# A change to a kernel

A Trainium2 kernel in raw Bass. Each change is traced through the code before it is run; then its result is given, and at the end why.

## The inputs

From the reference program:

~~~python
kernel_name = 'mk_vit_tower_d2_tok_img768_r4_2e6e39'
~~~

The reference program's inputs, by name, type and shape:

~~~text
x: float32 [32, 128, 192, 1]
L0_tok_dw_w: float32 [192, 1, 7, 1]
L0_tok_pw_w: float32 [192, 192]
L0_tok_pw_b: float32 [192]
L0_tok_ln_g: float32 [192]
L0_tok_ln_b: float32 [192]
L0_attn_e: float32 [2, 512, 192]
L0_attn_p: float32 [2, 512, 192]
L0_attn_ln_w: float32 [192]
L0_attn_W_qk: float32 [12, 192]
L0_attn_W_o: float32 [192, 2304]
L0_attn_wte: float32 [50257, 192]
L0_ffn_moe0_W1: float32 [192, 768]
L0_ffn_moe0_b1: float32 [768]
L0_ffn_moe0_W2: float32 [768, 192]
L0_ffn_moe0_b2: float32 [192]
L0_ffn_A1_W: float32 [5, 192, 768]
L0_ffn_A1_b: float32 [5, 768]
L0_ffn_A2_W: float32 [5, 768, 192]
L0_ffn_A2_b: float32 [5, 192]
L0_ffn_G_W: float32 [6, 192, 2]
L0_ffn_mids: int32 [64]
L1_attn_W_qkv: float32 [12, 16, 48]
L1_attn_b_qkv: float32 [12, 48]
L1_attn_W_out: float32 [192, 192]
L1_attn_b_out: float32 [192]
L1_ffn_in_weight: float32 [768, 192]
L1_ffn_in_bias: float32 [768]
L1_ffn_out_weight: float32 [768, 192]
~~~

## The kernel

This version passes the check below. Parts that the changes do not touch are left out, as marked.

~~~python
from contextlib import ExitStack
import concourse.bass as bass
from concourse import mybir
F32 = mybir.dt.float32
F32R = mybir.dt.float32r
ALU = mybir.AluOpType
ACT = mybir.ActivationFunctionType
AX = mybir.AxisListType
B, L, D = 32, 128, 192
DC = D // 2
TAPS, HALO = 7, 3
QUAD = 4
# ... lines 13 to 16 left out
HG = 4
BANK = 512
GW = H * D
VOCAB = 50257
WR = 8
NACC = 2
WPIECE = VOCAB // (L * WR)
WTAIL = VOCAB - WPIECE * L * WR
# ... lines 25 to 31 stand in the diff
        for lo, hi, at in parts:
            sp.dma_start(keep["raw1"][at:at + hi - lo, i, :], io[f"{name}_w1"][lo:hi]).then_inc(loaded, 16)
            n += 1
# ... lines 35 to 41 stand in the diff
def mixing_phase(nc, io, keep):
    with ExitStack() as ctx:
        def sb(name, shape, dt=F32):
            return ctx.enter_context(nc.sbuf_tensor(name, shape, dt))
        def psum(name, shape, dt=F32):
            return ctx.enter_context(nc.psum_tensor(name, shape, dt))
        def sem(name):
            return ctx.enter_context(nc.semaphore(name))
        h, ident, nhalf, identr = keep["h"], keep["ident"], keep["nhalf"], keep["identr"]
# ... lines 51 to 70 left out
        xn = [sb(f"xn{q}", [L, 2 * L]) for q in range(2)]
        xs_hi = [sb(f"xs_hi{q}", [L, 2, L], F32R) for q in range(2)]
        xs_lo = [sb(f"xs_lo{q}", [L, 2, L], F32R) for q in range(2)]
# ... lines 74 to 88 left out
        ring = [psum(f"ring{i}", [L, BANK]) for i in range(3)]
        y_ps = psum("y_ps", [L, BANK])
        o_ps = psum("o_ps", [L, BANK])
        s_ps = psum("s_ps", [L, 3, BANK])
# ... lines 93 to 104 left out
        w_hi = sem("w_hi")
        w_lo = sem("w_lo")
# ... lines 107 to 120 left out
        xs_hi_ready = sem("xs_hi_ready")
        xs_lo_ready = sem("xs_lo_ready")
# ... lines 123 to 160 left out
        def conv_part(run, c):
            lo, hi = conv_images(run)
            at = lo % QUAD
            return conv[lo // QUAD % 2][0:DC, c, at:at + hi - lo, :]
        G_BANK = (1, 2, 0, 1, 2)
        ODD = 2 * BANK + 256
        G_COLS = ((0, BANK), (ODD, ODD + BANK), (BANK, 2 * BANK), (ODD + BANK, GW), (2 * BANK, ODD))
        HI, LO, ENDS = 0, 1, 2
        @block.sync
        def _(sp):
# ... lines 171 to 175 left out
            sp.dma_start(ident[:], io["ident"]).then_inc(first_in, 16)
# ... lines 177 to 180 left out
            for at, heads in HALF_HEADS:
                for i, lo in enumerate(heads):
                    sp.dma_start(wqk[at:at + 64, 1, HG * i:HG * i + HG],
                                 io["w_qk"][L:D, lo:lo + HG]).then_inc(first_in, 16)
# ... lines 185 to 188 left out
            for i, parts in enumerate(WO_ROWS):
                for lo, hi, at in parts:
                    sp.dma_start(raw[i][at:at + hi - lo], wo_v[lo:hi]).then_inc(w_in, 16)
# ... lines 192 to 194 left out
            sp.dma_start(keep["b2"][:], io["ffn0_b2"].to_broadcast([L, D])).then_inc(ff_in, 16)
            load_feed_forward(sp, io, keep, "ffn0", ff_in)
            sp.wait_ge(tail_in, 16)
            sp.wait_ge(ff_in, 16 * (FF_LOADS + 1))
# ... lines 199 to 246 left out
        def _(dve):
            def convolve(run, lo, hi):
                first, last = conv_images(run)
                for i in range(lo, hi):
                    t, c = 1 + i // 2, i % 2
                    dst = conv_part(run, c)
# ... lines 253 to 256 left out
                    nc.vector.scalar_tensor_tensor(dst, x_pad[:, c, first:last, t:t + L], taps[:, c, t:t + 1], dst,
# ... lines 258 to 265 left out
            def ln1_b(k, q):
                dve.wait_ge(ln1_rstd, k + 1)
                nc.vector.scalar_tensor_tensor(ytmp[:], y_ps[:, 0:D], mv1[:, q, 0:1], ln_g[:], ALU.subtract,
# ... lines 269 to 280 left out
            def ln2_b(k, q):
                dve.wait_ge(ln2_rstd, k + 1)
                nc.vector.scalar_tensor_tensor(hc[:, q], h[:, k, :], mv2[:, q, 0:1], ln_w[:], ALU.subtract,
                                               ALU.mult).then_inc(hc_ready, 1)
            def low_part(k, q):
                dve.wait_ge(xs_hi_ready, k + 1)
                nc.vector.tensor_tensor(xs_lo[q][:].rearrange("p c l -> p (c l)"), o_ps[:, 0:2 * L],
                                        f32(xs_hi[q][:]).rearrange("p c l -> p (c l)"), ALU.subtract).then_inc(xs_lo_ready, 1)
# ... lines 289 to 307 left out
            def step(k, q, ahead2, ahead1, back1, back2):
# ... lines 309 to 315 left out
                if ahead1:
                    low_part(k + 1, 1 - q)
# ... lines 318 to 335 left out
            nc.vector.tensor_copy(identr[:], ident[:]).then_inc(identr_ready, 1)
# ... lines 337 to 351 left out
            low_part(0, 0)
# ... lines 353 to 357 left out
            dve.wait_ge(w_hi, 1)
            nc.vector.tensor_tensor(w3[:, LO, :], raw[0], f32(w3[:, HI, :]), ALU.subtract).then_inc(w_lo, 1)
            dve.wait_ge(w_hi, 2)
            for rows, cols in ((slice(64, 128), slice(0, ODD)), (slice(0, 64), slice(ODD, GW))):
                nc.vector.tensor_tensor(w3[rows, ENDS, cols], raw[1][rows, cols], f32(w3[rows, ENDS, cols]),
                                        ALU.subtract).then_inc(w_lo, 1)
# ... lines 364 to 369 left out
            def add_fix(images):
                lo, hi = images
                nc.vector.tensor_tensor(h[:, lo:hi, :], h[:, lo:hi, :], fix[:, None, :].to_broadcast([L, hi - lo, D]),
# ... lines 373 to 402 left out
        def _(act):
# ... lines 404 to 406 left out
            def high_part(k, q):
                act.wait_ge(hc_ready, k + 1)
                nc.scalar.activation(xn[q][:, 0:D], hc[:, q], ACT.Identity, scale=rstd2[:, q:q + 1]).then_inc(xn_ready, 1)
                nc.scalar.activation(xn[q][:, D:2 * L], hc[:, q, L:D], ACT.Identity,
                                     scale=rstd2[:, q:q + 1]).then_inc(xn_ready, 1)
            def take_xt(k, q):
                act.wait_ge(xt_in_bank, k + 1)
                nc.scalar.activation(xt[q][:].rearrange("p c l -> p (c l)"), o_ps[:, 0:2 * L],
                                     ACT.Copy).then_inc(xt_ready, 1)
                nc.scalar.activation(xs_hi[q][:].rearrange("p c l -> p (c l)"), o_ps[:, 0:2 * L],
                                     ACT.Copy).then_inc(xs_hi_ready, 1)
            def take_probs_t(k):
                for j in range(3):
                    act.wait_ge(pt_in_bank, k * 3 + (j + 1))
                    nc.scalar.activation(probs_t[:, HG * j:HG * j + HG, :].rearrange("p h l -> p (h l)"), ring[j][:],
                                         ACT.Copy).then_inc(bank_free[j], 1)
            def exps(k, q, j):
                act.wait_ge(nmax_ready, 3 * k + j + 1)
                for i in range(HG * j, HG * j + HG):
                    ins = nc.scalar.activation(probs[:, q, i, :], s_ps[:, j, L * (i % HG):L * (i % HG) + L],
                                               ACT.Exp, bias=nmax[:, q, i:i + 1], scale=-1.0,
                                               accum_out=rsum[:, q, i:i + 1])
                ins.then_inc(exp_ready, 1)
            def take_g(k, q, j):
                lo, hi = G_COLS[j]
                act.wait_ge(g_in_bank, k * 5 + (j + 1))
                nc.scalar.activation(g[q][:, lo:hi], ring[G_BANK[j]][:, 0:hi - lo],
                                     ACT.Copy).then_inc(bank_free[G_BANK[j]], 1)
            def tap0(run):
                lo, hi = conv_images(run)
                for c in range(2):
                    nc.scalar.activation(conv_part(run, c), x_pad[:, c, lo:hi, 0:L], ACT.Identity,
                                         scale=taps[:, c, 0:1]).then_inc(tap0_ready, 1)
            def step(k, q, ahead2, ahead1, back1):
# ... lines 441 to 452 left out
                if ahead2:
                    high_part(k + 2, q)
# ... lines 455 to 465 left out
            high_part(0, 0)
# ... lines 467 to 469 left out
            nc.scalar.activation(w3[:, HI, :], raw[0], ACT.Copy).then_inc(w_hi, 1)
            nc.scalar.activation(w3[:, ENDS, :], raw[1], ACT.Copy).then_inc(w_hi, 1)
            high_part(1, 1)
            act.wait_ge(quad1_in, 32)
            tap0(2)
            act.wait_ge(w_lo, 3)
# ... lines 476 to 479 left out
        def _(pe):
# ... lines 481 to 488 left out
            def wait_bank(i, n):
                if not (isinstance(n, int) and n <= 0):
                    pe.wait_ge(bank_free[i], n)
            def transpose_xn(k, q, back2):
# ... lines 493 to 495 left out
                for c in range(2):
                    ins = nc.tensor.transpose(o_ps[:, L * c:L * c + L], xn[q][:, L * c:L * c + L], ident[:])
                ins.then_inc(xt_in_bank, 1)
            HALF = ((0, 0), (64, 0), (0, HG))
            LATE, EARLY = slice(64, 128), slice(0, 64)
            def score_block(j, part, x, y, start):
                rows, queries, lo, keys = ((EARLY, LATE, 2, L), (LATE, LATE, 0, L), (EARLY, EARLY, 0, 64),
                                           (LATE, EARLY, 2, 64))[part]
                dst = s_ps[rows, j, :].rearrange("p (h l) -> p h l", h=HG)
                return nc.tensor.matmul(dst[:, lo:lo + 2, 0:keys], x[:, queries], y[:, lo:lo + 2, 0:keys], start=start,
                                        stop=not start, skip_group_check=True)
            def scores(k, q):
# ... lines 508 to 516 left out
                for banks in ((0, 1), (2,)):
                    for part in range(4):
                        for j in banks:
                            at, lo = HALF[j]
                            ins = score_block(j, part, xt[q][at:at + 64, 1, :], ys_half[at:at + 64, lo:lo + HG, :], False)
                            if part == 3:
                                ins.then_inc(s_ready, 1)
            def transpose_probs(k, q, used):
                pe.wait_ge(probs_ready, k + 1)
                for j in range(3):
                    wait_bank(j, used[j])
                    for i in range(HG):
                        ins = nc.tensor.transpose(ring[j][:, L * i:L * i + L], probs[:, q, HG * j + i, :], ident[:])
                    ins.then_inc(pt_in_bank, 1)
            def open_bank(q, j, used):
                lo, hi = G_COLS[j]
                at = 64 * (j % 2)
                wait_bank(G_BANK[j], used)
                nc.tensor.matmul(ring[G_BANK[j]][:, 0:hi - lo], xs_lo[q][at:at + 64, 1, :], w3[at:at + 64, ENDS, lo:hi],
                                 start=True, stop=False)
            def fill_bank(q, j):
                lo, hi = G_COLS[j]
                dst = ring[G_BANK[j]][:, 0:hi - lo]
                nc.tensor.matmul(dst, xs_hi[q][:, 0, :], w3[:, HI, lo:hi], start=False, stop=False)
                nc.tensor.matmul(dst, xs_hi[q][:, 0, :], w3[:, LO, lo:hi], start=False, stop=False)
                nc.tensor.matmul(dst, xs_lo[q][:, 0, :], w3[:, HI, lo:hi], start=False, stop=False)
                nc.tensor.matmul(dst, xs_hi[q][:, 1, :], w3[:, ENDS, lo:hi], start=False, stop=True).then_inc(g_in_bank, 1)
            def value_products(k, q, used):
                pe.wait_ge(xs_lo_ready, k + 1)
# ... lines 546 to 555 left out
            def attend(k, q):
                for j in (0, 1, 4, 5, 8, 9):
                    nc.tensor.matmul(o_ps[:, 0:D], probs_t[:, j, :], g[q][:, D * j:D * j + D], start=(j == 0),
                                     stop=False, skip_group_check=True)
                for j in (2, 3, 6, 7, 10, 11):
                    for rows, queries in ((EARLY, LATE), (LATE, EARLY)):
                        ins = nc.tensor.matmul(o_ps[rows, 0:D], probs_t[:, j, queries], g[q][:, D * j:D * j + D],
                                               start=False, stop=(j == H - 1), skip_group_check=True)
                ins.then_inc(pv_ready, 1)
            def step(k, q, ahead2, ahead1):
                b0, b1, b2 = (2 * k - 1, 3 * k - 1, 3 * k - 1) if k > 0 else (0, 0, 0)
                n = 1 if k > 0 else 0
                scores(k, q)
                if k > 0:
                    transpose_probs(k - 1, 1 - q, (b0, b1, b2))
# ... lines 571 to 574 left out
                if k == 0:
                    pe.wait_ge(w_lo, 3)
                value_products(k, q, (b0 + n, b1 + n, b2 + n))
                if k > 0:
                    if ahead1:
                        pe.wait_ge(xs_lo_ready, k + 2)
# ... lines 581 to 597 left out
            for i, (lo, hi) in enumerate(((0, 128), (64, 192), (128, 192))):
                nc.tensor.matmul(y_ps[0:hi - lo, i:i + 1], wte_sum[:, lo:hi], share[:], start=True, stop=False,
                                 skip_group_check=True)
                ins = nc.tensor.matmul(y_ps[0:hi - lo, i:i + 1], wte_tail[:, lo:hi], share[0:WTAIL], start=False,
                                       stop=True, skip_group_check=True)
# ... lines 603 to 618 left out
PAIR = 2
NPAIR = B // PAIR
NCLS = 6
# ... lines 622 to 629 left out
def store_class_tokens(sp, h, res, lo, hi, stored):
    for i in range(NCLS):
        q, t = i // 2, i % 2
        sp.dma_start(h[i:i + 1, lo:hi, :], res[B * q + lo:B * q + hi, t, :]).then_inc(stored, 16)
def feed_forward_phase(nc, io, keep, layer):
    with ExitStack() as ctx:
        def sb(name, shape, dt=F32):
            return ctx.enter_context(nc.sbuf_tensor(f"{name}_f{layer}", shape, dt))
        def psum(name, shape, dt=F32):
            return ctx.enter_context(nc.psum_tensor(f"{name}_f{layer}", shape, dt))
        def sem(name):
            return ctx.enter_context(nc.semaphore(f"{name}_f{layer}"))
        h, ident, nhalf, identr = keep["h"], keep["ident"], keep["nhalf"], keep["identr"]
# ... lines 643 to 651 stand in the diff
        stats = sb("stats", [L, PAIR, 6])
        mv = sb("mv", [L, 2, PAIR, 2])
        rstd = sb("rstd", [L, 2, PAIR])
        if first:
            b2, att = keep["b2"], keep["att"]
            Q, R = 3, 3 * B
# ... lines 658 to 662 left out
            hid_q = sb("hid_q", [128, HJ, 2, R])
            hid_t = sb("hid_t", [128, HJ, 2, R])
            lg = sb("lg", [R, 2, 2])
            gm = sb("gm", [R, 2])
            ge = sb("ge", [R, 2, 2])
            gate = sb("gate", [R, 2, 2])
            part = sb("part", [R, 2, D])
            part2 = sb("part2", [R, 2, D])
            res = keep["cls_res"]
        x_ps = [psum(f"x_ps{i}", [128, BANK]) for i in range(PAIR)]
        hid_ps = [psum(f"hid_ps{i}", [128, BANK]) for i in range(3)]
        out_ps = psum("out_ps", [L, PAIR, BANK])
        if first:
            cls_ps = psum("cls_ps", [128, BANK])
            xt_ps, lg_ps = cls_ps[0:DC, 0:4 * R], cls_ps[0:R, 4 * R:4 * R + 4 * NCLS]
            half_ps = cls_ps[0:R, 0:2 * D]
        stats_ready = sem("stats_ready")
# ... lines 680 to 689 stand in the diff
        g_lo = sem("g_lo")
        out_ready = sem("out_ready")
        half_added = sem("half_added")
        h_added = sem("h_added")
        stored = sem("stored")
        ATT_LOADS = 4
        cls = keep["cls"] if first else None
# ... lines 697 to 703 stand in the diff
            att_in = sem("att_in")
            c_step = sem("c_step")
            c_var_ready = sem("c_var_ready")
            c_rstd_ready = sem("c_rstd_ready")
            c_xf_ready = sem("c_xf_ready")
# ... lines 709 to 728 left out
        def _(sp):
            if first:
# ... lines 731 to 750 left out
                store_class_tokens(sp, h, res, 0, BREAK * PAIR, res_stored)
                sp.wait_ge(res_stored, 16 * NCLS)
            else:
                out_v = io["out"].rearrange("b l d -> l b d")
                with sp.Fori(0, NPAIR) as u:
                    sp.wait_ge(h_added, u + 1)
                    sp.dma_start(out_v[:, bass.ds(u * PAIR, PAIR), :], h[:, bass.ds(u * PAIR, PAIR), :]).then_inc(stored, 16)
                sp.wait_ge(stored, 16 * NPAIR)
        @block.gpsimd
        def _(pool):
            def rstd_of(u, q):
                pool.wait_ge(stats_ready, u + 1)
                nc.gpsimd.tensor_tensor(rstd[:, q, :], mv[:, q, :, 1], nhalf[:].to_broadcast([L, PAIR]),
                                        ALU.pow).then_inc(rstd_ready, 1)
            def add_b2(u):
                pool.wait_ge(xf_ready, u * PAIR + PAIR)
                pair = bass.ds(u * PAIR, PAIR) if not isinstance(u, int) else slice(u * PAIR, u * PAIR + PAIR)
                nc.gpsimd.tensor_tensor(h[:, pair, :], h[:, pair, :], b2[:, None, :].to_broadcast([L, PAIR, D]),
# ... lines 769 to 792 left out
        def _(dve):
            def normalise(u, q):
                for i in range(PAIR):
                    nc.vector.bn_stats(stats[:, i], h[:, u * PAIR + i, :])
                    dve.drain()
                    ins = nc.vector.bn_aggr(mv[:, q, i], stats[:, i])
                ins.then_inc(stats_step, 1)
                dve.wait_ge(stats_step, u + 1)
                nc.vector.tensor_scalar(mv[:, q, :, 1], mv[:, q, :, 1], EPS_LN, None, ALU.add).then_inc(stats_ready, 1)
# ... lines 802 to 819 stand in the diff
                nc.vector.tensor_tensor(gl[q][:, c], gf[:, c], f32(gh[q][:, c]), ALU.subtract).then_inc(g_lo, 1)
            def add_to_h(u):
                if first:
                    dve.wait_ge(b2_added, u + 1)
                dve.wait_ge(out_ready, u + 1)
                hp = h[:, bass.ds(u * PAIR, PAIR), :] if not isinstance(u, int) else h[:, u * PAIR:u * PAIR + PAIR, :]
# ... lines 826 to 838 left out
            def class_norm():
                dve.wait_ge(c_rstd_ready, 1)
                for t in range(2):
                    nc.vector.tensor_scalar(c_xf[:, t, :], cls["tok"][:, t, :], c_mv[:, t, 0:1], c_rstd[:, t:t + 1],
                                            ALU.subtract, ALU.mult).then_inc(c_xf_ready, 1)
            def class_logits():
                dve.wait_ge(lg_in_bank, 1)
                for t in range(2):
                    for q in range(Q):
                        rows, i = slice(B * q, B * q + B), 2 * q + t
                        at = 2 * NCLS * t + 2 * i
                        ins = nc.vector.tensor_copy(lg[rows, t, :], lg_ps[rows, at:at + 2])
                        ins.then_inc(lg_taken, 1)
            def class_shift():
                dve.wait_ge(lg_taken, 2 * Q)
                small(nc.vector.tensor_reduce(gm[:], lg[:], AX.X, ALU.max))
                nc.vector.tensor_tensor(lg[:], lg[:], gm[:, :, None].to_broadcast([R, 2, 2]),
                                        ALU.subtract).then_inc(lg_shifted, 1)
# ... lines 857 to 884 left out
                    if t == 0:
                        small(ins)
                ins.then_inc(res_ready, 1)
            def step(u, q, ahead4, ahead3, ahead2, ahead1, back1):
# ... lines 889 to 903 stand in the diff
            normalise(0, 0)
# ... lines 905 to 927 stand in the diff
                dve.wait_ge(tok_in, 16 * NCLS)
            step(0, 0, True, True, True, True, False)
            if first:
                class_statistics()
# ... lines 932 to 944 left out
                if first and u == LOW_AT:
                    class_low()
                if first and u == HIGH_AT:
                    class_high()
# ... lines 949 to 957 stand in the diff
                    act.wait_ge(g_lo, u * 3 + (i - 2))
                for c in (2 * i, 2 * i + 1):
                    ins = nc.scalar.activation(gf[:, c, :], hid_ps[i][:, T2 * (c % 2):T2 * (c % 2) + T2], ACT.Gelu,
                                               bias=b1[:, c:c + 1])
                ins.then_inc(gelu_ready, 1)
                c = slice(2 * i, 2 * i + 2)
                act.wait_ge(gelu_ready, u * 3 + (i + 1))
                nc.scalar.activation(gh[q][:, c], gf[:, c], ACT.Copy).then_inc(g_hi, 1)
            def class_exp():
                act.wait_ge(lg_shifted, 1)
                nc.scalar.activation(ge[:], lg[:], ACT.Exp).then_inc(exp_ready, 1)
            def class_gelu(i):
                e, half = i // 2, i % 2
                n = 2 * B if e < Q else R
                act.wait_ge(c_hid_in_bank, i + 1)
                for j in range(3):
                    f = 3 * half + j
                    src = cls_ps[:, n * j:n * j + n]
                    if e < Q:
                        src = src.rearrange("p (t b) -> p t b", t=2)
                        dst = hid_q[:, f, :, B * e:B * e + B]
                    else:
                        dst = hid_t[:, f, e - Q, :]
                    ins = nc.scalar.activation(dst, src, ACT.Gelu, bias=cls["a1b"][:, e, f:f + 1])
                ins.then_inc(c_gelu_ready, 1)
            def step(u, q, ahead3, ahead1):
                unit = 2 * (u - UNIT0)
                units = first and 0 <= unit < 2 * NEXP
                if first and 0 <= unit - 2 < 2 * NEXP:
                    class_gelu(unit - 1)
                if ahead1:
# ... lines 989 to 995 stand in the diff
                    class_gelu(unit)
                if ahead1:
                    gelu(u + 1, 1 - q, 2)
# ... lines 999 to 1013 stand in the diff
            for u in range(2, NPAIR):
                step(u, u % 2, u + 3 < NPAIR, u + 1 < NPAIR)
# ... lines 1016 to 1043 stand in the diff
                    pe.wait_ge(h_added, u)
                for i in range(PAIR):
                    t = slice(L * i, L * i + L)
                    for c in range(HJ):
                        nc.tensor.matmul(out_ps[:, i, 0:2 * D], gh[q][:, c, t], w2[:, c].rearrange("f s d -> f (s d)"),
                                         start=(c == 0), stop=False, skip_group_check=True)
                pe.wait_ge(g_lo, u * 3 + 3)
                for i in range(PAIR):
                    t = slice(L * i, L * i + L)
                    for c in range(HJ):
                        ins = nc.tensor.matmul(out_ps[:, i, 0:D], gl[q][:, c, t], w2[:, c, 0, :], start=False,
                                               stop=(c == HJ - 1), skip_group_check=True)
                ins.then_inc(out_ready, 1)
            def transpose_classes():
                pe.wait_ge(c_xf_ready, 2)
                for t in range(2):
                    for c in range(2):
                        at = (2 * c + t) * R
                        ins = nc.tensor.transpose(xt_ps[:, at:at + R], c_xf[:, t, DC * c:DC * c + DC], ident[0:R, 0:R])
# ... lines 1063 to 1093 left out
            def class_low():
                pe.wait_ge(a2_in, 16 * NEXP)
                pe.wait_ge(c_gelu_ready, 2 * NEXP)
                for t in range(2):
                    for j in range(HJ):
                        for q in range(Q):
                            rows = slice(B * q, B * q + B)
                            ins = nc.tensor.matmul(half_ps[rows, D * t:D * t + D], hid_t[:, j, t, rows],
                                                   cls["a2"][:, q, j, :], start=(j == 0), stop=(j == HJ - 1),
                                                   skip_group_check=True)
                ins.then_inc(low_in_bank, 1)
            def class_high():
                pe.wait_ge(low_taken, 1)
                for t in range(2):
                    for j in range(HJ):
                        ins = nc.tensor.matmul(half_ps[:, D * t:D * t + D], hid_q[:, j, t, :], cls["a2"][:, Q + t, j, :],
                                               start=(j == 0), stop=(j == HJ - 1))
                ins.then_inc(high_in_bank, 1)
            def step(u, q, ahead2, ahead1):
# ... lines 1113 to 1124 left out
                if first and 0 <= unit < 2 * NEXP:
                    class_hidden(unit + 1)
                if first and u == LOW_AT:
                    class_low()
                if first and u == HIGH_AT:
# ... lines 1130 to 1143 stand in the diff
                step(u, u % 2, u + 2 < NPAIR, u + 1 < NPAIR)
def attention_phase(nc, io, keep):
    with ExitStack() as ctx:
        def sb(name, shape, dt=F32):
            return ctx.enter_context(nc.sbuf_tensor(f"{name}_a", shape, dt))
        def psum(name, shape, dt=F32):
            return ctx.enter_context(nc.psum_tensor(f"{name}_a", shape, dt))
        def sem(name):
            return ctx.enter_context(nc.semaphore(f"{name}_a"))
        h, ident, nhalf = keep["h"], keep["ident"], keep["nhalf"]
        att = keep["att"]
        raw1, raw2, w1, w2 = keep["raw1"], keep["raw2"], keep["w1"], keep["w2"]
# ... lines 1156 to 1158 left out
        mv = sb("mv", [L, 2, 2])
        rstd = sb("rstd", [L, 2])
# ... lines 1161 to 1168 left out
        on = [sb(f"on{q}", [L, H, 32]) for q in range(2)]
        ot = [sb(f"ot{q}", [128, GR, L]) for q in range(2)]
        aqk = sb("aqk", [128, GR, 128])
        mvo = sb("mvo", [128, GR, D])
        bank = psum("bank", [128, 8, BANK])
        O, X, Q, ON, NEG, OT, Y = range(7)
        def groups(b):
            return bank[:, b, 0:GL].rearrange("m (g l) -> m g l", g=GR)
        set_up = sem("set_up")
        ff_in = sem("ff_in")
        w1_hi = sem("w1_hi")
        w2_hi = sem("w2_hi")
        cls_stored = sem("cls_stored")
        STORED = B - 4 * PAIR
        aggr_step = sem("aggr_step")
        var_ready = sem("var_ready")
        rstd_ready = sem("rstd_ready")
        xp_ready = sem("xp_ready")
        x_in_bank = sem("x_in_bank")
# ... lines 1188 to 1212 left out
        def _(sp):
            store_class_tokens(sp, h, keep["cls_res"], STORED, B, cls_stored)
            load_feed_forward(sp, io, keep, "ffn1", ff_in)
            sp.wait_ge(cls_stored, 16 * NCLS)
            sp.wait_ge(ff_in, 16 * FF_LOADS)
        @block.gpsimd
        def _(pool):
            def rstd_of(k):
                pool.wait_ge(var_ready, k + 1)
                nc.gpsimd.tensor_tensor(rstd[:, k % 2:k % 2 + 1], mv[:, k % 2, 1:2], nhalf[:],
                                        ALU.pow).then_inc(rstd_ready, 1)
# ... lines 1224 to 1226 left out
                nc.gpsimd.memset(xp[i][:, :, :, ONE], 1.0).then_inc(set_up, 1)
            for q in range(2):
                nc.gpsimd.memset(on[q][:], 0.0).then_inc(set_up, 1)
            nc.gpsimd.memset(nmax[:], 0.0).then_inc(set_up, 1)
            for k in range(B):
# ... lines 1232 to 1240 stand in the diff
        @block.vector
        def _(dve):
            def row_max(k):
                dve.wait_ge(s_ready, k + 1)
                for p in range(ROWS):
                    nc.vector.tensor_reduce(nmax[:, :, p, ONE], groups(p), AX.X, ALU.max,
                                            negate=True).then_inc(nmax_ready, 1)
            def add_to_h(k):
                dve.wait_ge(y_in_bank, k + 1)
                nc.vector.tensor_tensor(h[:, k, :], bank[:, Y, 0:D], h[:, k, :], ALU.add).then_inc(h_added, 1)
            def variance(k):
                nc.vector.bn_stats(stats[:], h[:, k, :])
                dve.drain()
                nc.vector.bn_aggr(mv[:, k % 2], stats[:]).then_inc(aggr_step, 1)
                dve.wait_ge(aggr_step, k + 1)
                nc.vector.tensor_scalar(mv[:, k % 2, 1:2], mv[:, k % 2, 1:2], EPS_LN, None, ALU.add).then_inc(var_ready, 1)
# ... lines 1257 to 1259 left out
            def normalise(k):
                dve.wait_ge(on_in_bank, k + 1)
                heads = bank[:, ON, 0:GL].rearrange("l (i d) -> l i d", i=H)
# ... lines 1263 to 1266 left out
            def centre(k):
                dve.wait_ge(rstd_ready, k + 1)
# ... lines 1269 to 1271 left out
                nc.vector.tensor_scalar(xp[k % XBUF][:].rearrange("l g p d -> l (g p) d")[:, :, 0:HD],
                                        h[:, k, :].rearrange("l (i d) -> l i d", i=H), mv[:, q, 0:1], rstd[:, q:q + 1],
                                        ALU.subtract, ALU.mult).then_inc(xp_ready, 1)
# ... lines 1275 to 1292 left out
        def _(act):
            def take_kt(k):
                act.wait_ge(x_in_bank, k + 1)
                nc.scalar.activation(kt[k % KBUF][:], groups(X), ACT.Copy).then_inc(kt_ready, 1)
            def take_qt(k):
                act.wait_ge(q_in_bank, k + 1)
                nc.scalar.activation(qt[k % 2][:], groups(Q), ACT.Copy).then_inc(qt_ready, 1)
            def take_o(k):
                act.wait_ge(o_in_bank, k + 1)
                nc.scalar.activation(o_sb[:], groups(O), ACT.Copy).then_inc(o_taken, 1)
            def take_ot(k):
                act.wait_ge(ot_in_bank, k + 1)
                nc.scalar.activation(ot[k % 2][:], groups(OT), ACT.Copy).then_inc(ot_ready, 1)
            def exps(k, half):
                act.wait_ge(st_ready, k + 1)
                for p in (2 * half, 2 * half + 1):
                    nc.scalar.activation(probs_t[k % 2][:, p, :], bank[:, ROWS + p, 0:GL], ACT.Exp).then_inc(exp_ready, 1)
            act.wait_ge(aqk_in_bank, 1)
            nc.scalar.activation(aqk[:], bank[:, 0:GR, 0:128], ACT.Copy, scale=SCALE).then_inc(aqk_ready, 1)
            act.wait_ge(mvo_in_bank, 1)
            nc.scalar.activation(mvo[:], bank[:, ROWS:ROWS + GR, 0:D], ACT.Copy).then_inc(mvo_ready, 1)
            for t in range(FIRST, LAST):
# ... lines 1315 to 1321 left out
                    take_kt(t + 3)
                if 0 <= t + 2 < B:
                    take_qt(t + 2)
                if 0 <= t - 2 < B:
# ... lines 1326 to 1332 stand in the diff
        def _(pe):
            def fold_weights():
                for g in range(GR):
                    ins = nc.tensor.matmul(bank[:, g, 0:128], att["wq"][:, g, :], att["wk"][:, g, :], start=True,
                                           stop=True)
                ins.then_inc(aqk_in_bank, 1)
                for g in range(GR):
                    ins = nc.tensor.matmul(bank[:, ROWS + g, 0:D], att["wv"][:, g, :], att["wo"][:, g, :], start=True,
                                           stop=True)
                ins.then_inc(mvo_in_bank, 1)
            def scores(k):
# ... lines 1344 to 1348 left out
                for g in range(GR):
                    for p in range(ROWS):
                        rows = slice(32 * p, 32 * p + 32)
                        ins = nc.tensor.matmul(bank[:, p, L * g:L * g + L], qt[k % 2][rows, g, :],
                                               kt[k % KBUF][rows, g, :], start=True, stop=True)
                ins.then_inc(s_ready, 1)
            def scores_t(k):
# ... lines 1356 to 1362 left out
                for g in range(GR):
                    for p in range(ROWS):
                        rows = slice(32 * p, 32 * p + 32)
                        ins = nc.tensor.matmul(bank[:, ROWS + p, L * g:L * g + L], kt[k % KBUF][rows, g, :],
                                               qm[rows, g, :], start=True, stop=True)
                ins.then_inc(st_ready, 1)
            def attend(k, scored):
# ... lines 1370 to 1373 left out
                for g in range(GR):
                    for p in range(ROWS):
                        ins = nc.tensor.matmul(bank[32 * p:32 * p + 32, O, L * g:L * g + L], xp[k % XBUF][:, g, p, :],
                                               probs_t[k % 2][:, p, L * g:L * g + L], start=True, stop=True)
                ins.then_inc(o_in_bank, 1)
            def transpose_x(k, scored):
# ... lines 1380 to 1387 left out
                for g in range(GR):
                    ins = nc.tensor.transpose(groups(X)[:, g], xp[k % XBUF][:, g].rearrange("l p d -> l (p d)"), ident[:])
                ins.then_inc(x_in_bank, 1)
# ... lines 1391 to 1399 left out
            def turn_o(k, scored):
# ... lines 1401 to 1404 left out
                for g in range(GR):
                    ins = nc.tensor.transpose(groups(ON)[:, g], o_sb[:, g, :], ident[:])
                ins.then_inc(on_in_bank, 1)
            def transpose_nmax(k, weighted):
# ... lines 1409 to 1413 left out
                for g in range(GR):
                    ins = nc.tensor.transpose(groups(NEG)[:, g], nmax[:, g].rearrange("l p d -> l (p d)"), ident[:])
                ins.then_inc(nmax_in_bank, 1)
            def transpose_on(k, weighted):
# ... lines 1418 to 1421 left out
                for g in range(GR):
                    ins = nc.tensor.transpose(groups(OT)[:, g],
                                              on[k % 2][:, ROWS * g:ROWS * g + ROWS].rearrange("l p d -> l (p d)"), ident[:])
                ins.then_inc(ot_in_bank, 1)
            def project_out(k, weighted):
# ... lines 1427 to 1430 left out
                for g in range(GR):
                    ins = nc.tensor.matmul(bank[:, Y, 0:D], ot[k % 2][:, g, :], mvo[:, g, :], start=(g == 0),
# ... lines 1433 to 1455 left out
def program(nc, io):
    with ExitStack() as ctx:
        def sb(name, shape, dt=F32):
            return ctx.enter_context(nc.sbuf_tensor(name, shape, dt))
        keep = {
            "h": sb("h", [L, B, D]),
# ... lines 1462 to 1474 stand in the diff
            "wk": sb("wk_a", [HROWS, GR, 128]),
            "wv": sb("wv_a", [HROWS, GR, 128]),
            "wo": sb("wo_a", [HROWS, GR, D]),
        }
        keep["cls_res"] = sb("cls_res", [3 * B, 2, D])
        with ExitStack() as classes:
            def cls_sb(name, shape):
                return classes.enter_context(nc.sbuf_tensor(f"cls_{name}", shape, F32))
            keep["cls"] = {
                "tok": cls_sb("tok", [3 * B, 2, D]),
                "a1": cls_sb("a1", [DC, NEXP, 2, HID]),
                "a1b": cls_sb("a1b", [128, NEXP, HJ]),
                "a2": cls_sb("a2", [128, NEXP, HJ, D]),
# ... lines 1488 to 1491 left out
            feed_forward_phase(nc, io, keep, 0)
        attention_phase(nc, io, keep)
        feed_forward_phase(nc, io, keep, 1)
def kernel(**inputs):
# ... lines 1496 to 1514 left out
    data = {
# ... lines 1516 to 1526 left out
        "ffn0_b1": get("L0_ffn_moe0_b1").reshape(HJ, 128).T,
# ... lines 1528 to 1530 left out
        "a1b": get("L0_ffn_A1_b").reshape(NEXP, HJ, 128).transpose(2, 0, 1),
# ... lines 1532 to 1539 left out
        "ffn1_b1": get("L1_ffn_in_bias").reshape(HJ, 128).T,
        "ffn1_w2": get("L1_ffn_out_weight"),
        "ident": np.eye(L, dtype=np.float32),
# ... lines 1543 to 1555 left out
~~~

## The check

Each version is built for the chip and then run in the instruction-level simulator with its race detector on. The run must end, and the outputs must be finite and agree with the reference within bounds. A version can fail by a data race, a semaphore race, a deadlock, NaN or inf, wrong values, a read of memory that it has not written, or a refusal by the build. The simulator fills memory that was never written with NaN and refuses most reads of bytes that still belong to an earlier tile. The race detector takes semaphore waits and drains, with what follows from them, as order. Queue order serves between TensorE's matmuls and transposes, except in the row-tile case below; on another engine it does not order a compute instruction's write after an earlier compute instruction's read, whatever the distance. It also counts as data races, when nothing orders them, two engines on one PSUM bank and 32-partition quadrant, reads included; two matmuls from different row tiles of one tiling mode into one bank and quadrant; and two Pool instructions in which different Q7 cores both read or both write the same 16 partitions, the cores being counted from each operand's start partition. A wait on an engine's compute instruction covers its earlier compute instructions. Most reads of SBUF or PSUM bytes last written under another tensor's name are refused, padding included.

## Change 1, to the kernel above

~~~diff
--- before.py
+++ after.py
@@ -25,7 +25,8 @@
 EPS_TOK, EPS_LN = 1e-6, 1e-5
 HID = 768
 HJ = HID // 128
-STACKS = ([(0, 128, 0)], [(128, 192, 0), (0, 64, 64)], [(64, 192, 0)])
+STACKS = ([(0, 128, 0)], [(128, 192, 0), (128, 192, 64)])
+W1_HI, W1_ENDS, W1_LO = 0, 1, 2
 def load_feed_forward(sp, io, keep, name, loaded):
     n = 0
     for i, parts in enumerate(STACKS):
@@ -35,7 +36,8 @@
     sp.dma_start(keep["raw2"][:], io[f"{name}_w2"].rearrange("(j p) d -> p j d", p=128)).then_inc(loaded, 16)
     sp.dma_start(keep["b1"][:], io[f"{name}_b1"]).then_inc(loaded, 16)
     return n + 2
-FF_LOADS = 6
+FF_LOADS = 5
+ENDS_LOW = ((slice(64, 128), slice(0, 384)), (slice(0, 64), slice(384, HID)))
 SCALE = float(D) ** -0.5
 def f32(ap):
     return ap.bitcast(F32)
@@ -643,9 +645,9 @@
         first = layer == 0
         T2 = PAIR * L
         raw1, raw2, b1, w1, w2 = keep["raw1"], keep["raw2"], keep["b1"], keep["w1"], keep["w2"]
-        xf = sb("xf", [L, PAIR, D])
-        xn = [sb(f"xn{q}", [L, PAIR, 2 * D], F32R) for q in range(2)]
-        xs = [sb(f"xs{q}", [128, 3, T2], F32R) for q in range(2)]
+        xf = [sb(f"xf{q}", [L, PAIR, 2 * L]) for q in range(2)]
+        xs_hi = [sb(f"xs_hi{q}", [128, 2, T2], F32R) for q in range(2)]
+        xs_lo = [sb(f"xs_lo{q}", [128, 2, T2], F32R) for q in range(2)]
         gf = sb("gf", [128, HJ, T2])
         gh = [sb(f"gh{q}", [128, HJ, T2], F32R) for q in range(2)]
         gl = [sb(f"gl{q}", [128, HJ, T2], F32R) for q in range(2)]
@@ -680,10 +682,10 @@
         stats_step = sem("stats_step")
         rstd_ready = sem("rstd_ready")
         xf_ready = sem("xf_ready")
-        xn_hi = sem("xn_hi")
-        xn_lo = sem("xn_lo")
+        ends_ready = sem("ends_ready")
         x_in_bank = sem("x_in_bank")
-        xs_ready = sem("xs_ready")
+        xs_hi_ready = sem("xs_hi_ready")
+        xs_lo_ready = sem("xs_lo_ready")
         hid_in_bank = sem("hid_in_bank")
         gelu_ready = sem("gelu_ready")
         g_hi = sem("g_hi")
@@ -697,7 +699,6 @@
         if first:
             w_hi = sem("w_hi")
             w_lo = sem("w_lo")
-            w_pad = sem("w_pad")
             b2_added = sem("b2_added")
             tok_in = sem("tok_in")
             cls_in = sem("cls_in")
@@ -802,18 +803,14 @@
             def centre(u, q):
                 dve.wait_ge(rstd_ready, u + 1)
                 for i in range(PAIR):
-                    nc.vector.tensor_scalar(xf[:, i, :], h[:, u * PAIR + i, :], mv[:, q, i, 0:1], rstd[:, q, i:i + 1],
+                    nc.vector.tensor_scalar(xf[q][:, i, 0:D], h[:, u * PAIR + i, :], mv[:, q, i, 0:1], rstd[:, q, i:i + 1],
                                             ALU.subtract, ALU.mult).then_inc(xf_ready, 1)
-            def low_part(u, q):
-                dve.wait_ge(xn_hi, u + 1)
-                nc.vector.tensor_tensor(xn[q][:, :, D:2 * D], xf[:], f32(xn[q][:, :, 0:D]),
-                                        ALU.subtract).then_inc(xn_lo, 1)
-                dve.wait_ge(xn_lo, u + 1)
-            def take_xs(u, q):
-                for i in range(PAIR):
-                    dve.wait_ge(x_in_bank, u * PAIR + (i + 1))
-                    nc.vector.tensor_copy(xs[q][:, :, L * i:L * i + L],
-                                          x_ps[i][:, 0:3 * L].rearrange("p (s l) -> p s l", l=L)).then_inc(xs_ready, 1)
+            def split_x(u, q):
+                dve.wait_ge(x_in_bank, u + 1)
+                hi, lo = (x[q][:].rearrange("p c t -> p (c t)") for x in (xs_hi, xs_lo))
+                nc.vector.tensor_copy(hi, x_ps[q][:]).then_inc(xs_hi_ready, 1)
+                dve.wait_ge(xs_hi_ready, u + 1)
+                nc.vector.tensor_tensor(lo, x_ps[q][:], f32(hi), ALU.subtract).then_inc(xs_lo_ready, 1)
             def low_gelu(u, q, i):
                 c = slice(2 * i, 2 * i + 2)
                 dve.wait_ge(g_hi, u * 3 + (i + 1))
@@ -889,15 +886,13 @@
                 if back1:
                     add_to_h(u - 1)
                 if ahead2:
-                    take_xs(u + 2, q)
+                    split_x(u + 2, q)
                 if ahead3:
                     centre(u + 3, 1 - q)
                 if ahead1:
                     low_gelu(u + 1, 1 - q, 0)
                 if ahead4:
                     normalise(u + 4, q)
-                if ahead3:
-                    low_part(u + 3, 1 - q)
                 if ahead1:
                     low_gelu(u + 1, 1 - q, 1)
                     low_gelu(u + 1, 1 - q, 2)
@@ -905,23 +900,20 @@
             normalise(1, 1)
             centre(0, 0)
             normalise(2, 0)
-            low_part(0, 0)
             if first:
-                nc.vector.memset(f32(w1[64:128, 4, :]), 0.0).then_inc(w_pad, 1)
-                dve.wait_ge(w_hi, 3)
-                nc.vector.tensor_tensor(w1[:, 3, :], raw1[:, 0, :], f32(w1[:, 0, :]), ALU.subtract).then_inc(w_lo, 1)
-                nc.vector.tensor_tensor(w1[0:64, 4, :], raw1[0:64, 1, :], f32(w1[0:64, 1, :]),
-                                        ALU.subtract).then_inc(w_lo, 1)
-            take_xs(0, 0)
+                dve.wait_ge(w_hi, 1)
+                nc.vector.tensor_tensor(w1[:, W1_LO, :], raw1[:, 0, :], f32(w1[:, W1_HI, :]), ALU.subtract).then_inc(w_lo, 1)
+                for rows, cols in ENDS_LOW:
+                    nc.vector.tensor_tensor(w1[rows, W1_ENDS, cols], raw1[rows, 1, cols], f32(w1[rows, W1_ENDS, cols]),
+                                            ALU.subtract).then_inc(w_lo, 1)
+            split_x(0, 0)
             centre(1, 1)
             normalise(3, 1)
-            low_part(1, 1)
             if first:
-                dve.wait_ge(w_hi, 4)
+                dve.wait_ge(w_hi, 2)
                 nc.vector.tensor_tensor(w2[:, :, 1, :], raw2[:], f32(w2[:, :, 0, :]), ALU.subtract).then_inc(w_lo, 1)
-            take_xs(1, 1)
+            split_x(1, 1)
             centre(2, 0)
-            low_part(2, 0)
             for i in range(3):
                 low_gelu(0, 0, i)
             if first:
@@ -949,9 +941,9 @@
             add_to_h(NPAIR - 1)
         @block.scalar
         def _(act):
-            def high_part(u, q):
+            def double_ends(u, q):
                 act.wait_ge(xf_ready, u * PAIR + PAIR)
-                nc.scalar.activation(xn[q][:, :, 0:D], xf[:], ACT.Copy).then_inc(xn_hi, 1)
+                nc.scalar.activation(xf[q][:, :, D:2 * L], xf[q][:, :, L:D], ACT.Copy).then_inc(ends_ready, 1)
             def gelu(u, q, i):
                 act.wait_ge(hid_in_bank, u * 3 + (i + 1))
                 if not (isinstance(u, int) and u == 0):
@@ -989,7 +981,7 @@
                     gelu(u + 1, 1 - q, 0)
                     gelu(u + 1, 1 - q, 1)
                 if ahead3:
-                    high_part(u + 3, 1 - q)
+                    double_ends(u + 3, 1 - q)
                 if units:
                     if unit == 0:
                         act.wait_ge(cls_in, 16 * 7)
@@ -999,15 +991,14 @@
                 if first and u == UNIT0 + 1:
                     class_exp()
             if first:
-                for i in range(3):
-                    nc.scalar.activation(w1[:, i, :], raw1[:, i, :], ACT.Copy).then_inc(w_hi, 1)
-            high_part(0, 0)
+                nc.scalar.activation(w1[:, 0:2, :], raw1[:], ACT.Copy).then_inc(w_hi, 1)
+            double_ends(0, 0)
             if first:
                 nc.scalar.activation(w2[:, :, 0, :], raw2[:], ACT.Copy).then_inc(w_hi, 1)
-            high_part(1, 1)
+            double_ends(1, 1)
             gelu(0, 0, 0)
             gelu(0, 0, 1)
-            high_part(2, 0)
+            double_ends(2, 0)
             gelu(0, 0, 2)
             step(0, 0, True, True)
             step(1, 1, True, True)
@@ -1016,28 +1007,45 @@
         @block.tensor
         def _(pe):
             def transpose_x(u, q):
-                pe.wait_ge(xn_lo, u + 1)
-                if not (isinstance(u, int) and u == 0):
-                    pe.wait_ge(xs_ready, u * PAIR)
+                pe.wait_ge(ends_ready, u + 1)
+                if u > 1:
+                    pe.wait_ge(xs_lo_ready, u - 1)
                 for i in range(PAIR):
-                    for s in range(3):
-                        ins = nc.tensor.transpose(x_ps[i][:, L * s:L * s + L].bitcast(F32R),
-                                                  xn[q][:, i, L * s:L * s + L], identr[:])
-                    ins.then_inc(x_in_bank, 1)
+                    for c in range(2):
+                        at = T2 * c + L * i
+                        ins = nc.tensor.transpose(x_ps[q][:, at:at + L], xf[q][:, i, L * c:L * c + L], ident[:])
+                ins.then_inc(x_in_bank, 1)
+            def block_of(c):
+                return hid_ps[c // 2][:, T2 * (c % 2):T2 * (c % 2) + T2], slice(128 * c, 128 * c + 128)
+            def open_block(q, c):
+                dst, cols = block_of(c)
+                rows = slice(0, 64) if c < 3 else slice(64, 128)
+                nc.tensor.matmul(dst, w1[rows, W1_ENDS, cols], xs_lo[q][rows, 1, :], start=True, stop=False,
+                                 skip_group_check=True)
+            def fill_block(q, c):
+                dst, cols = block_of(c)
+                nc.tensor.matmul(dst, w1[:, W1_HI, cols], xs_hi[q][:, 0, :], start=False, stop=False, skip_group_check=True)
+                nc.tensor.matmul(dst, w1[:, W1_HI, cols], xs_lo[q][:, 0, :], start=False, stop=False, skip_group_check=True)
+                nc.tensor.matmul(dst, w1[:, W1_LO, cols], xs_hi[q][:, 0, :], start=False, stop=False, skip_group_check=True)
+                ins = nc.tensor.matmul(dst, w1[:, W1_ENDS, cols], xs_hi[q][:, 1, :], start=False, stop=True,
+                                       skip_group_check=True)
+                if c % 2 == 1:
+                    ins.then_inc(hid_in_bank, 1)
             def hidden(u, q):
-                pe.wait_ge(xs_ready, u * PAIR + PAIR)
-                for c in range(HJ):
-                    bank, at = hid_ps[c // 2], T2 * (c % 2)
-                    if c % 2 == 0 and not (isinstance(u, int) and u == 0):
-                        pe.wait_ge(gelu_ready, u * 3 + (c // 2 - 2))
-                    cols = slice(128 * c, 128 * c + 128)
-                    for s in range(4):
-                        nc.tensor.matmul(bank[:, at:at + T2], w1[:, s, cols], xs[q][:, s % 3, :], start=(s == 0),
-                                         stop=False)
-                    ins = nc.tensor.matmul(bank[:, at:at + T2], w1[:, 4, cols], xs[q][:, 1, :], start=False,
-                                           stop=True)
-                    if c % 2 == 1:
-                        ins.then_inc(hid_in_bank, 1)
+                def bank_taken(i):
+                    if u > 0:
+                        pe.wait_ge(gelu_ready, u * 3 + (i - 2))
+                pe.wait_ge(xs_lo_ready, u + 1)
+                bank_taken(0)
+                bank_taken(1)
+                for c in range(3):
+                    if c == 1:
+                        bank_taken(2)
+                    open_block(q, c)
+                    open_block(q, c + 3)
+                    fill_block(q, c)
+                for c in range(3, HJ):
+                    fill_block(q, c)
             def project(u, q):
                 pe.wait_ge(g_hi, u * 3 + 3)
                 if not (isinstance(u, int) and u == 0):
@@ -1130,14 +1138,13 @@
                     class_high()
             transpose_x(0, 0)
             if first:
-                pe.wait_ge(w_lo, 2)
-                pe.wait_ge(w_pad, 1)
+                pe.wait_ge(w_lo, 3)
             hidden(0, 0)
             transpose_x(1, 1)
             hidden(1, 1)
             transpose_x(2, 0)
             if first:
-                pe.wait_ge(w_lo, 3)
+                pe.wait_ge(w_lo, 4)
             project(0, 0)
             step(1, 1, True, True)
             for u in range(2, NPAIR):
@@ -1232,9 +1239,11 @@
                 rstd_of(k)
                 if k == B // 2 + 6:
                     pool.wait_ge(w1_hi, 1)
-                    nc.gpsimd.tensor_tensor(w1[:, 3, :], raw1[:, 0, :], f32(w1[:, 0, :]), ALU.subtract)
+                    nc.gpsimd.tensor_tensor(w1[:, W1_LO, :], raw1[:, 0, :], f32(w1[:, W1_HI, :]), ALU.subtract)
                 if k == B // 2 + 8:
-                    nc.gpsimd.tensor_tensor(w1[0:64, 4, :], raw1[0:64, 1, :], f32(w1[0:64, 1, :]), ALU.subtract)
+                    for rows, cols in ENDS_LOW:
+                        nc.gpsimd.tensor_tensor(w1[rows, W1_ENDS, cols], raw1[rows, 1, cols],
+                                                f32(w1[rows, W1_ENDS, cols]), ALU.subtract)
                 if k == B // 2 + 12:
                     pool.wait_ge(w2_hi, 1)
                     nc.gpsimd.tensor_tensor(w2[:, :, 1, :], raw2[:], f32(w2[:, :, 0, :]), ALU.subtract)
@@ -1326,7 +1335,7 @@
                     take_ot(t - 2)
                 if t == B // 2:
                     act.wait_ge(ff_in, 16 * FF_LOADS)
-                    nc.scalar.activation(w1[:, 0:3, :], raw1[:], ACT.Copy).then_inc(w1_hi, 1)
+                    nc.scalar.activation(w1[:, 0:2, :], raw1[:], ACT.Copy).then_inc(w1_hi, 1)
                 if t == B // 2 + 4:
                     nc.scalar.activation(w2[:, :, 0, :], raw2[:], ACT.Copy).then_inc(w2_hi, 1)
         @block.tensor
@@ -1462,13 +1471,13 @@
             "ident": sb("ident", [L, L]),
             "identr": sb("identr", [L, L], F32R),
             "nhalf": sb("nhalf", [L, 1]),
-            "raw1": sb("raw1", [128, 3, HID]),
+            "raw1": sb("raw1", [128, 2, HID]),
             "raw2": sb("raw2", [128, HJ, D]),
             "b1": sb("b1", [128, HJ]),
             "b2": sb("b2", [L, D]),
         }
         mixing_phase(nc, io, keep)
-        keep["w1"] = sb("w1", [128, 5, HID], F32R)
+        keep["w1"] = sb("w1", [128, 3, HID], F32R)
         keep["w2"] = sb("w2", [128, HJ, 2, D], F32R)
         keep["att"] = {
             "wq": sb("wq_a", [HROWS, GR, 128]),
~~~

### Trace

1. The diff, hunk by hunk.
- `STACKS`, `FF_LOADS`, `ENDS_LOW`: `raw1` is loaded by three DMAs instead of four, in two stacks. Rows 128 to 191 land at partitions 0 and 64 of stack 1.
- Feed-forward buffers: `xf` becomes two tiles of [128, 2, 256]; `xs_hi` and `xs_lo` replace `xn` and `xs`.
- Semaphores: `ends_ready`, `xs_hi_ready`, `xs_lo_ready` come; `xn_hi`, `xn_lo`, `xs_ready`, `w_pad` go.
- VectorE: `split_x` replaces `low_part` and `take_xs`; the low parts of stack 1's weights are formed in place in `w1[:, W1_ENDS]`.
- ScalarE: `double_ends` replaces `high_part`; one copy fills `w1[:, 0:2]`.
- TensorE: fp32 transposes go into one bank `x_ps[q]`; `open_block` and `fill_block` replace the old loop in `hidden`.
- Attention phase: Pool forms the low parts on `ENDS_LOW`; ScalarE copies two stacks.
- `raw1` shrinks to [128, 2, 768] and `w1` to [128, 3, 768].

2. Loads and space. `load_feed_forward` issues 1 + 2 stack DMAs, then `raw2` and `b1`, so 5, which matches `FF_LOADS = 5`. Stack 1 is written at partitions 0:64 and 64:128, so `raw1` is complete. In bytes per partition, `xf`, `xn`, `xs` took 1536 + 6144 + 6144 = 13824; the new tiles take 4096 + 4096 + 4096 = 12288. `w1` and `raw1` shrink too, so space is no concern.

3. Is all of `xf` written before the transpose? `centre` writes columns 0:192, `double_ends` waits `xf_ready` at 2u + 2 and copies 128:192 to 192:256, and `transpose_x` waits `ends_ready` at u + 1. Columns 128:256 transpose to the ends on partitions 0:64 and again on 64:128. Reuse: `centre(2, 0)` comes after `split_x(0, 0)`, whose `x_in_bank` wait at 1 covers the transposes of unit 0. In a middle step, `centre(u + 3)` follows the previous step's `split_x(u + 1)`. Both closed.

4. Can `x_ps[q]` be overwritten early? Destinations `T2 * c + L * i` are 0, 128, 256, 384, filling one bank. At u = 2 the wait is `xs_lo_ready >= 1`, the completion of `split_x(0)`; at u = 15 it is 14. Both VectorE reads are covered, the high copy being earlier and itself awaited.

5. Can `split_x(u + 2)` overwrite operands that `hidden(u)` still reads? VectorE ran `low_gelu(u, q, 2)` before, which waits `g_hi` at 3u + 3. ScalarE reached that after `hid_in_bank` at 3u + 3, attached to the last matmul of block 5. That matmul ends the unit, so the operands are free.

6. Does waiting for bank 2 at c = 1 make a cycle? In `hidden(1, 1)` the waits are `gelu_ready` 1, 2, 3. `gelu(0, 0, 2)` follows `double_ends(2, 0)`, which needs `centre(2, 0)`, which follows `split_x(1, 1)`. The needed `transpose_x(1, 1)` is issued before `hidden(1, 1)`. No cycle there. The middle order in the TensorE step is left out, but the required earlier GELU does not need the new unit's hidden blocks.

7. Weights in layer 0. `w_hi` reaches 1 for `w1` and 2 for `w2`; `w_lo` reaches 3 before `hidden(0, 0)` and 4 before `project(0, 0)`. `ENDS_LOW` makes rows 64:128 low for columns 0:384 and rows 0:64 low for 384:768. Each subtraction writes exactly the bytes it reads, and both SBUF inputs start in the same quadrant, at 64 or at 0. `open_block` uses rows 0:64 for c < 3 and 64:128 otherwise, so it picks the high rows.

8. Row tiles. Bank 1 gets block 3 from rows 64:128, then block 2 from rows 0:64. The full-height `fill_block(0)` and `fill_block(1)` stand between them. Adjacent opens go to banks 0 and 1, 0 and 2, then 1 and 2. No adjacent pair of row tiles shares a bank.

9. Do the written bits survive the interleaving? Bank 1 holds blocks 2 and 3; bank 2 holds blocks 4 and 5. `open_block(q, 3)` starts block 3 and, before `fill_block(q, 3)`, `open_block(q, 2)` issues `start=True` in bank 1. The Trainium skill's PSUM page states that the first-matmul flag clears bits over the whole 2 KiB bank in the written quadrants. The first fill of block 3 therefore overwrites its opened sum. Block 5's open does the same to block 4. What is lost is `w_hi * x_lo` over 64 inputs for 256 of the 768 hidden columns. The result stays finite and differs by roughly a rounding residue; the bounds are not stated. `skip_group_check=True` removes the group check's objection to it.

10. Attention-phase Pool. At k = 24 the order is `rstd_of(24)`, then
`nc.gpsimd.tensor_tensor(w1[rows, W1_ENDS, cols], raw1[rows, 1, cols], ...)` with rows 64:128. `rstd_of` reads `mv` and writes `rstd` on 128 partitions, so cores 4 to 7 serve partitions 64:128. The new instruction starts at partition 64; counted from its start partition, cores 0 to 3 serve those same partitions. The old code started at partition 0, where the cores coincided.

11. Does anything order that pair? `rstd_of(24)` waits `var_ready` before its own issue, and no wait stands between it and the new instruction. The skill's GPSIMD page says consecutive Pool instructions are not a barrier between the cores. The later `rstd_of(25)` waits only on VectorE's `var_ready`, which does not cover the uncounted `ENDS_LOW` instruction either. The bytes differ, but the check's rule is worded by 16-partition groups, reads included. Both the reads (`mv` against `raw1` and `w1`) and the writes (`rstd` against `w1`) fall under it.

12. Between the two `ENDS_LOW` parts: cores 0 to 3 on 64:128, then on 0:64, so no partitions are shared. The W1_LO instruction starts at 0 on all 128 and agrees with `rstd_of`. The ScalarE copy of `w1[:, 0:2]` is covered by `w1_hi`.

13. Weighing. The Pool conflict sits in program order without a wait and would be reported during the attention phase, before outputs are compared. The lost partial sums are certain but small and show only at the comparison, if the bounds are tight. The forecast is a data race, with wrong values as the runner-up.

Verdict before the run: it fails with a data race (chance of passing: 9 in 100).

### Result

The version failed with a data race.

~~~text
PsumBankConflict: PSUM bank conflict (core 0): PE WRITE(hid_ps1_f0) and the earlier PE WRITE(hid_ps1_f0) both use PSUM bank 3, partitions 0-31, and nothing orders them: the earlier instruction is PE instruction #2671 and engine PE is only synchronized with PE instructions through #2669. PSUM collision: two Tensor Engine matmuls from different row tiles (stationary operands at SBUF partitions 64 and 0, tiling mode 64x128) write the same PSUM bank quadrant (partitions 0-127 and 0-127) without ordering. The PE array runs different row tiles of one tiling mode concurrently; on trn2 this is NRT error 1004 (PSUM_COLLISION) at 4 or more fp32 columns per matmul and silently wrong sums at 1-2 columns.
Prior Instruction I-7657 :  PE Matmult out=[dt.float32@hid_ps1_f0_set+256:[[512, 128], [1, 256]]] in=[dt.float32r@xs_lo0_f0_set+33024:[[512, 64], [1, 256]], dt.float32r@w1_set+148608:[[2304, 64], [1, 128]]] start_tensor_calc=True stop_tensor_calc=False tile_size=(64, 128) tile_position=(64, 0) 
Current Instruction I-7668 :  PE Matmult out=[dt.float32@hid_ps1_f0_set:[[512, 128], [1, 256]]] in=[dt.float32r@xs_lo0_f0_set+256:[[512, 64], [1, 256]], dt.float32r@w1_set+1024:[[2304, 64], [1, 128]]] start_tensor_calc=True stop_tensor_calc=False tile_size=(64, 128) tile_position=(0, 0) 
~~~

## Trying a fix

The message names two start=True matmuls into hid_ps1_f0: I-7657, block 3 from rows 64:128, and I-7668, block 2 from rows 0:64. Both are 64x128 tiles. `fill_block(0)`, opens 1 and 4 and `fill_block(1)` stand between them, ten instructions; queue order does not serve across row tiles, and PE is synchronized only through #2669, before #2671. The line `rows = slice(0, 64) if c < 3 else slice(64, 128)` puts blocks 2 and 3 of one bank on different tiles. One repair is one row tile per bank: a boundary at 512, without new waits in `hidden`. Steps 9 to 11 also hold: an open must not clear an unfilled open, so blocks are filled first; Pool's `ENDS_LOW` pair needs completion waits on both sides.

~~~diff
--- before.py
+++ after.py
@@ -38,5 +38,5 @@
     return n + 2
 FF_LOADS = 5
-ENDS_LOW = ((slice(64, 128), slice(0, 384)), (slice(0, 64), slice(384, HID)))
+ENDS_LOW = ((slice(64, 128), slice(0, 512)), (slice(0, 64), slice(512, HID)))
 SCALE = float(D) ** -0.5
 def f32(ap):
@@ -1020,5 +1020,5 @@
             def open_block(q, c):
                 dst, cols = block_of(c)
-                rows = slice(0, 64) if c < 3 else slice(64, 128)
+                rows = slice(0, 64) if c < 4 else slice(64, 128)
                 nc.tensor.matmul(dst, w1[rows, W1_ENDS, cols], xs_lo[q][rows, 1, :], start=True, stop=False,
                                  skip_group_check=True)
@@ -1039,12 +1039,15 @@
                 bank_taken(0)
                 bank_taken(1)
-                for c in range(3):
-                    if c == 1:
-                        bank_taken(2)
+                bank_taken(2)
+                for c in range(2):
                     open_block(q, c)
-                    open_block(q, c + 3)
+                    open_block(q, c + 4)
                     fill_block(q, c)
-                for c in range(3, HJ):
+                    if c == 0:
+                        fill_block(q, 4)
+                for c in (2, 3):
+                    open_block(q, c)
                     fill_block(q, c)
+                fill_block(q, 5)
             def project(u, q):
                 pe.wait_ge(g_hi, u * 3 + 3)
@@ -1186,4 +1189,5 @@
         w1_hi = sem("w1_hi")
         w2_hi = sem("w2_hi")
+        ends_low = sem("ends_low")
         cls_stored = sem("cls_stored")
         STORED = B - 4 * PAIR
@@ -1242,7 +1246,9 @@
                     nc.gpsimd.tensor_tensor(w1[:, W1_LO, :], raw1[:, 0, :], f32(w1[:, W1_HI, :]), ALU.subtract)
                 if k == B // 2 + 8:
+                    pool.wait_ge(rstd_ready, k + 1)
                     for rows, cols in ENDS_LOW:
                         nc.gpsimd.tensor_tensor(w1[rows, W1_ENDS, cols], raw1[rows, 1, cols],
-                                                f32(w1[rows, W1_ENDS, cols]), ALU.subtract)
+                                                f32(w1[rows, W1_ENDS, cols]), ALU.subtract).then_inc(ends_low, 1)
+                    pool.wait_ge(ends_low, 2)
                 if k == B // 2 + 12:
                     pool.wait_ge(w2_hi, 1)
~~~

Banks 0 and 1 now open only from rows 0:64 and bank 2 only from 64:128. Every open finds its bank's other block filled or untouched, and `hid_in_bank` still rises in bank order 0, 1, 2. The earlier wait for bank 2 precedes only block 0, which signals nothing, so no cycle is added. Pool waits on completed work of its own. The remaining risk is a fault in left-out lines or in numerical bounds that the first stop hid; a pass is likely. Chance of passing: 82 in 100.

The patched version passed the check.

The pass confirms that one row tile per bank removes the reported pair; the patched version was not run on a chip. The patch cures the fault in the layout. It gives up one of three half-height pairs, since blocks 2 and 3 now open alone, and lets bank 2's wait hold block 0 too. The fill order ran only together with it, so no run proves that order alone.

## Why change 1 failed

The deciding rule is the check's and the message's: TensorE queue order does not serve across row tiles of one tiling mode that write one PSUM bank and quadrant, and full-height matmuls in between did not count as order. The skill's PSUM page also leaves that synchronisation to software. The old `hidden` used full-height operands only.

Whether these two would overlap on a chip is unclear: the skill says matmuls start and end in program order, yet gives full-height ones in between no exemption.

The trace in hindsight. Outcome right, cause wrong: the Pool pair of steps 10 and 11 was ranked first. Step 8 met the real pair and dismissed it: "The full-height `fill_block(0)` and `fill_block(1)` stand between them"; neither these nor non-adjacency is order across row tiles. Step 13, "would be reported during the attention phase": the report came in layer 0's feed-forward, earlier.

The Pool hazard stands by the check's rule, but no run reached it unguarded; the patched version adds `pool.wait_ge(rstd_ready, k + 1)` and `pool.wait_ge(ends_low, 2)`.

Step 9's cleared bits are right for blocks 3 and 4. The patched version fills 4 before opening 5, and 2 before opening 3, so no opened product is lost. Whether the bounds would have caught the loss over 256 columns was not run to comparison.

To carry over. When matmuls on half the contraction rows are introduced, list for each PSUM bank and 32-partition quadrant every row tile that writes it. Where two row tiles of one tiling mode write the same one, require one tile for both, another bank for one, or a wait on the earlier matmul's completion or an explicit drain between them, because intervening full-height matmuls did not count as order in this check.
